# A change to a kernel

A Trainium2 kernel in raw Bass. Each change is traced through the code before it is run; then its result is given, and at the end why.

## The inputs

From the reference program:

~~~python
kernel_name = 'mk_metaformer_d4_conv_nchw256_r4_b543c5'
~~~

The reference program's inputs, by name, type and shape:

~~~text
x: float32 [8, 64, 32, 32]
L0_conv_bn_gamma: float32 [64]
L0_conv_bn_beta: float32 [64]
L0_conv_wk: float32 [64, 64]
L0_conv_bk: float32 [64]
L0_conv_wq: float32 [64, 64]
L0_conv_bq: float32 [64]
L0_conv_wv: float32 [64, 64]
L0_conv_bv: float32 [64]
L0_conv_w_fc1: float32 [2, 2]
L0_conv_b_fc1: float32 [2]
L0_conv_w_fc2: float32 [2, 2]
L0_conv_b_fc2: float32 [2]
L0_conv_w_se: float32 [2]
L0_conv_b_se: float32 []
L0_conv_w_rep: float32 [64, 64]
L0_conv_b_rep: float32 [64]
L0_ffn_gate_w: float32 [64, 16]
L0_ffn_gate_b: float32 [16]
L0_ffn_w1: float32 [16, 64, 128]
L0_ffn_w2: float32 [16, 64, 128]
L0_ffn_w3: float32 [16, 128, 64]
L1_conv_w1: float32 [16, 64]
L1_conv_w2: float32 [64, 16]
L1_conv_w_exp: float32 [8, 16]
L1_conv_weight: float32 [8, 64, 64, 3, 3]
L1_ffn_Wg: float32 [64, 8]
L1_ffn_bg: float32 [8]
L1_ffn_W1: float32 [8, 64, 256]
L1_ffn_b1: float32 [8, 256]
L1_ffn_W2: float32 [8, 256, 64]
L1_ffn_b2: float32 [8, 64]
L2_conv_conv_w: float32 [16, 64]
L2_conv_conv_b: float32 [16]
L2_conv_conv_k_w: float32 []
L2_conv_conv_k_b: float32 []
L2_conv_conv_k2_w: float32 []
L2_conv_conv_k2_b: float32 []
L2_conv_conv_kernel_w: float32 [25]
L2_conv_conv_kernel_b: float32 [25]
L2_conv_conv_kernel2_w: float32 [9]
L2_conv_conv_kernel2_b: float32 [9]
L2_conv_fuse_w: float32 [32, 16]
L2_conv_fuse_b: float32 [32]
L2_conv_adap_b: float32 [16]
L2_conv_atrous_b: float32 [16]
L2_ffn_Wg: float32 [64, 8]
L2_ffn_bg: float32 [8]
L2_ffn_W1: float32 [8, 64, 256]
L2_ffn_b1: float32 [8, 256]
L2_ffn_W2: float32 [8, 256, 64]
L2_ffn_b2: float32 [8, 64]
L3_conv_offset_w: float32 [18, 64, 3, 3]
L3_conv_offset_b: float32 [18]
L3_conv_deform_w: float32 [64, 64, 3, 3]
L3_conv_gn_gamma: float32 [64]
L3_conv_gn_beta: float32 [64]
L3_ffn_gate_w: float32 [64, 16]
L3_ffn_gate_b: float32 [16]
L3_ffn_w1: float32 [16, 64, 128]
L3_ffn_w2: float32 [16, 64, 128]
L3_ffn_w3: float32 [16, 128, 64]
~~~

## The kernel

This version passes the check below. Parts that the changes do not touch are left out, as marked.

~~~python
from contextlib import ExitStack
import numpy as np
import concourse.bass as bass
from concourse import mybir
ALU = mybir.AluOpType
ACT = mybir.ActivationFunctionType
F32 = mybir.dt.float32
F32R = mybir.dt.float32r
AX = mybir.AxisListType
P = 128
B, C, H, W = 8, 64, 32, 32
HALVES = 2
IMAGES = B // HALVES
PIX = H * W
N = IMAGES * PIX
TILES = N // P
BANK = 512
HEADS = 2
HK = C // HEADS
CM = 16
# ... lines 21 to 25 left out
CHUNK = BANK
CHUNKS = N // CHUNK
# ... lines 28 to 33 left out
def keep_awake(k, pe, out, passes):
    for _ in range(passes):
        pe.matmul(out[:, 0:2 * P], k.identity[:], spread(k.identity[:], 1, 2), start=True, stop=True)
def banks(k, start, *shape):
    count = 1
    for size in shape:
        count *= size
    own = k.ps[:, start:start + count, :]
    return own.rearrange("p (a b) c -> p a b c", a=shape[0]) if len(shape) == 2 else own
class Norm:
    PAIRS = CHUNKS // 2
# ... lines 45 to 47 left out
        self.k, self.s, self.eps, self.turn = k, k.ln, eps, turn
        self.chunks, self.pairs = turn * CHUNKS, turn * self.PAIRS
        self.mean, self.var, self.wide = banks(k, 0, 4), k.ps[:, 4, :], banks(k, 5, 2)
    def quarter(self, q):
        return slice(q * self.QUARTER, (q + 1) * self.QUARTER)
# ... lines 53 to 135 left out
def layer_norm(k, turn, eps, loads, router=None, stats=None):
    nc, xn = k.nc, k.xn
# ... lines 138 to 140 left out
    with ExitStack() as ctx:
        if router:
            top_two, w, tokens = router
            raw_pairs = k.mixtures * m.PAIRS
# ... lines 145 to 151 stand in the diff
        def _(sp):
# ... lines 153 to 158 stand in the diff
        def _(pe):
            def loaded(i):
                pe.wait_ge(k.image_loaded[i * CHUNK // PIX], 16 * HALVES)
# ... lines 162 to 212 left out
        def _(act):
# ... lines 214 to 217 left out
            def highs(n):
                for i in (2 * n, 2 * n + 1):
                    act.wait_ge(s.normed, chunks + i + 1)
                    act.copy(tokens[0][:, chunk(i)], xn[:, chunk(i)]).then_inc(g.high, 1)
            def keep_raw(n):
                act.wait_ge(g.raw, raw_pairs + n + 1)
                if n >= 2:
# ... lines 225 to 230 stand in the diff
            m.deviations(act, 2)
            squares(3)
            m.deviations(act, 3)
            if router:
# ... lines 235 to 247 left out
            def _(pool):
                pool.wait_ge(g.w_low, w.pieces)
                for i in range(EARLY):
                    pool.wait_ge(g.high, split_base + i + 1)
                    token_low(k, pool, tokens, i)
# ... lines 253 to 296 left out
class TopTwo:
    PAIRS = CHUNKS // 2
    OPS = 17
    STEPS = 16
# ... lines 301 to 306 left out
        self.logits, self.equal, self.rank = (sb(n, [P, T, m.experts]) for n in ("logits", "equal", "rank"))
        self.one_hot = [sb(f"one_hot{i}", [P, T, m.experts]) for i in range(2)]
        self.best = [sb(f"best{i}", [P, T]) for i in range(2)]
        self.place, self.small = sb("place", [P, T]), sb("small", [P, 4, T])
        self.step = k.mixtures * self.PAIRS * self.STEPS
        self.pairs = k.mixtures * self.PAIRS
    def done(self, pair):
        return (self.pairs + pair + 1) * self.STEPS
    def op(self, dve, pair, j):
        k, E, T = self.k, self.experts, self.tiles
        own = slice(pair * T, (pair + 1) * T)
        i = j // 6
        logits, equal, rank, place = self.logits[:, own, :], self.equal[:, own, :], self.rank[:, own, :], self.place[:, own]
# ... lines 320 to 329 left out
        elif j in (1, 7):
            ins = dve.tensor_tensor(equal, logits, spread(self.best[i][:, own], 2, E), ALU.is_equal)
        elif j in (2, 8):
            ins = dve.tensor_tensor(rank, equal, spread(k.countdown[:, 0:E], 1, T), ALU.mult)
        elif j in (3, 9):
            ins = dve.tensor_reduce(place, rank, AX.X, ALU.max)
        elif j in (4, 10):
# ... lines 337 to 356 left out
        own = slice(pair * self.tiles, (pair + 1) * self.tiles)
        act.wait_ge(self.k.gt.gap, self.pairs + pair + 1)
        act.activation(self.small[:, 1, own], self.small[:, 0, own], ACT.Tanh, scale=-0.5).then_inc(self.k.gt.tanh, 1)
def half(h):
    return slice(h * C, (h + 1) * C)
# ... lines 362 to 369 left out
    for own in pieces:
        pool.tensor_copy(w.high[:, own], w.first[:, own]).then_inc(k.gt.w_high, 1)
    for own in pieces:
# ... lines 373 to 385 left out
        self.k, self.E, self.s, self.top_two = k, E, k.mx, top_two
        self.spread = ctx.enter_context(k.nc.sbuf_tensor(name + "gates", [P, self.SLOTS, CHUNK], F32))
        self.own = k.gate[:, 0:HALVES * TILES * E].rearrange("p (t w) -> p t w", w=HALVES * E)
# ... lines 389 to 419 left out
        place = x[:, chunk(CHUNKS - 1)]
        dve.tensor_tensor(place, place, gated, ALU.add).then_inc(self.s.added.semaphore, 1)
    def wait(self, dve, n):
        self.s.gate[n % self.SLOTS].wait(dve, 16 * HALVES * (n // self.SLOTS + 1))
# ... lines 424 to 455 left out
def mixture_swiglu(k, ctx, w, tokens, top_two, following):
# ... lines 457 to 459 left out
    STEPS = CHUNKS * E
    name = f"mx{k.mixtures}_"
    weights = (w.high, w.low)
    def sb(n, shape):
        return ctx.enter_context(nc.sbuf_tensor(name + n, shape, F32))
    hidden, gated = sb("hidden", [P, HIDDEN, HALVES, CHUNK]), sb("gated", [P, GATED, CHUNK])
# ... lines 466 to 472 stand in the diff
        turns = min(CHUNKS - 1, i + (1 if e > TURN_AT else 0))
# ... lines 474 to 477 left out
    def _(pe):
        def first_layer(n):
# ... lines 480 to 485 stand in the diff
                s.act.wait(pe, n - FIRST + 1)
# ... lines 487 to 560 left out
    def _(dve):
        def multiply(n):
            s.act.wait(dve, n + 1)
            s.second.wait(dve, n + 1)
            halves = HALVES if n % 2 == 0 or n == STEPS - 1 else 1
            own = hidden[:, n % HIDDEN, 0:halves, :]
            dve.tensor_tensor(own, second[:, 0:halves, :], own, ALU.mult).then_inc(s.hidden.semaphore, 1)
# ... lines 568 to 589 left out
        for n in range(0, STEPS, 2):
            if n >= 2:
                multiply(n - 1)
            if n // (2 * E) + 1 < top_two.PAIRS:
                choose(n // (2 * E) + 1, n % (2 * E) // 2)
            multiply(n)
# ... lines 596 to 603 stand in the diff
            following.head_vector(dve)
    @block.gpsimd
    def _(pool):
        def multiply(m):
            s.act.wait(pool, m + 1)
            s.kept.wait(pool, m // 2 + 1)
            own = hidden[:, m % HIDDEN, 1, :]
            pool.tensor_tensor(own, kept[:, m // 2 % KEPT, :], own, ALU.mult).then_inc(s.other.semaphore, 1)
# ... lines 612 to 628 left out
    def _(sp):
        gates.serve(sp, following is None, TURN_AT + 4)
# ... lines 631 to 633 left out
def mixture_gelu(k, ctx, w, tokens, top_two, following):
    nc, x, s = k.nc, k.x, k.mx
    E = GELU.experts
    F = GELU.hidden // P
    BLOCKS, HIDDEN, OUT, GATED = 3, 4, 2, 3
    STEPS = CHUNKS * E
    name = f"mx{k.mixtures}_"
    weights = (w.high, w.low)
    def sb(n, shape):
        return ctx.enter_context(nc.sbuf_tensor(name + n, shape, F32))
# ... lines 644 to 650 stand in the diff
        turns = min(CHUNKS - 1, i + (1 if e > TURN_AT else 0))
# ... lines 652 to 655 left out
    def _(pe):
        def first_layer(n):
# ... lines 658 to 663 stand in the diff
                own = n * F + f
# ... lines 665 to 740 left out
    def _(pool):
        pool.wait_ge(k.gt.step, top_two.done(0))
        for i in range(EARLY, CHUNKS):
            token_low(k, pool, tokens, i)
        for n in range(STEPS - 1):
            s.gated.wait(pool, n + 1)
            if n >= 1:
                s.added.wait(pool, n)
            place = x[:, chunk(n // E)]
            pool.tensor_tensor(place, place, gated[:, n % GATED, :], ALU.add).then_inc(s.added.semaphore, 1)
    @block.sync
    def _(sp):
        gates.serve(sp, following is None, E // 2)
# ... lines 754 to 756 left out
def conv0(k, layer, turn):
    nc, x, xn, s = k.nc, k.x, k.xn, k.c0
    QUADS = HALVES * HEADS
    GROUP = 4
    GROUPS = TILES // GROUP
    with ExitStack() as ctx:
# ... lines 763 to 766 left out
        halves, quads, heads = sb("halves", [P, P]), sb("quads", [P, QUADS]), sb("heads", [P, P])
        gamma, beta, bk, b_rep, b_se = (cols[:, i:i + 1] for i in range(5))
        k.loads += mixture_loads(k, layer, ctx)
        loads = layer_loads(k, [(wk, "c0_wk"), (wqv, "c0_wqv"), (cols, "c0_cols"), (wrep, "c0_wrep"), (fc, "c0_fc"),
# ... lines 771 to 777 stand in the diff
        query = sb("query", [P, N])
# ... lines 779 to 786 left out
# ... lines 787 to 793 stand in the diff
        def _(pe):
# ... lines 795 to 800 stand in the diff
# ... lines 801 to 866 left out
        def _(pool):
            def shift(r):
                pool.wait_ge(s.q_max, r + 1)
                pool.tensor_tensor(q_quarter(r), q_quarter(r), spread(q_max[:, r * 8:(r + 1) * 8, :], 3, HK),
                                   ALU.subtract).then_inc(s.q_shift, 1)
            def soften(r):
                pool.wait_ge(s.q_scale, r + 1)
                pool.tensor_tensor(q_quarter(r), q_quarter(r), spread(q_max[:, r * 8:(r + 1) * 8, :], 3, HK),
                                   ALU.mult).then_inc(s.q_soft, 1)
            split_weights(k, pool)
            for r in range(4):
                shift(r)
            for r in range(4):
                soften(r)
# ... lines 881 to 912 left out
        def _(dve):
            step = [0]
            def done(ins):
                step[0] += 1
                ins.then_inc(s.step, 1)
                dve.wait_ge(s.step, step[0])
# ... lines 919 to 985 left out
            for c in range(N // BANK):
                dve.wait_ge(s.out_ps, c + 1)
                place = x[:, c * BANK:(c + 1) * BANK]
                dve.scalar_tensor_tensor(out=place, in0=ps[:, 6 + c % 2, :], scalar=b_rep, in1=place,
# ... lines 990 to 1036 stand in the diff
    CELL = H // POOL
    CELLS = POOL * POOL
    PAD = W + 2
    HALF = H // 2
    KERNEL = TAPS * C
    RING = 3
    with ExitStack() as ctx:
# ... lines 1044 to 1051 left out
        padded = sb("padded", [P, IMAGES, PAD, PAD])
        row_sum, cells = sb("row_sum", [P, IMAGES * H * POOL]), sb("cells", [P, IMAGES * CELLS])
        total, squeezed = sb("total", [P, IMAGES]), sb("squeezed", [HALVES * RED, IMAGES])
# ... lines 1055 to 1058 left out
        kernel = sb("kernel", [P, IMAGES, KERNEL])
# ... lines 1060 to 1067 stand in the diff
            pool.wait_ge(s.kernel, IMAGES)
            split_weights(k, pool)
        @block.scalar
# ... lines 1071 to 1076 stand in the diff
                           scale=1.0 / PIX).then_inc(s.squeezed, 1)
            act.wait_ge(s.logit, 1)
            act.activation(routing[:], expert[:], ACT.Sigmoid).then_inc(s.routing, 1)
            following.head_scalar(act)
        @block.tensor
        def _(pe):
# ... lines 1083 to 1101 left out
            pe.wait_ge(s.added, 2 * HALVES * 3)
            following.head_tensor(pe, lambda i: pe.wait_ge(s.added, 2 * HALVES * (i // 2 + 1)))
        @block.vector
        def _(dve):
            step = [0]
            def done(ins):
# ... lines 1108 to 1113 stand in the diff
            dve.tensor_reduce(total[:], cells[:].rearrange("p (j c) -> p j c", c=CELLS), AX.X,
                              ALU.add).then_inc(s.total, 1)
# ... lines 1116 to 1118 left out
            dve.wait_ge(k.fetched_sem, k.fetched)
# ... lines 1120 to 1147 left out
def conv2(k, layer, turn):
    nc, x, xn, s = k.nc, k.x, k.xn, k.c2
    K, TAPS, A, ATAPS = 5, 25, 3, 9
    ON_TENSOR = 6
    PAD = W + 4
    Q = HALVES * CM
    HALF = H // 2
    with ExitStack() as ctx:
# ... lines 1156 to 1164 left out
        total, g = sb("total", [P, IMAGES]), sb("g", [P, 1])
        taps, raw = sb("taps", [P, TAPS + ATAPS]), sb("raw", [P, TAPS + ATAPS])
        f = sb("f", [P, PAD, PAD])
        near, bias = sb("near", [P, H, W]), sb("bias", [P, 1])
# ... lines 1169 to 1171 left out
        by_near = sb("by_near", [P, ON_TENSOR + ATAPS, P])
# ... lines 1173 to 1194 stand in the diff
            pe.wait_ge(s.f, 2)
            pe.wait_ge(s.bias, 1)
# ... lines 1197 to 1203 left out
            for c in range(2):
# ... lines 1205 to 1207 left out
                for t, a in shared:
                    pe.wait_ge(s.by_both, a + 1)
                    every_image(c, by_both[:, a, :], view(t), False, False)
                pe.wait_ge(s.near, len(summed))
                every_image(c, fuse[:, 0, :], near, False, True).then_inc(s.out_ps, 1)
# ... lines 1213 to 1220 stand in the diff
            act.wait_ge(s.cleared, 1)
# ... lines 1222 to 1228 stand in the diff
            act.wait_ge(s.g_ps, 1)
            act.activation(g[:], g_ps[:, 0:1], ACT.Relu, bias=conv_b, scale=1.0 / PIX).then_inc(s.g, 1)
            act.wait_ge(s.taps, 1)
            for i, t in enumerate(streamed + [t for t, _ in shared]):
                act.activation(by_near[:, i, :], fuse[:, 0, :], ACT.Copy,
                               scale=taps[:, t:t + 1]).then_inc(s.by_near, 1)
            following.head_scalar(act)
        @block.gpsimd
        def _(pool):
            pool.memset(f[:], 0.0).then_inc(s.cleared, 1)
            split_weights(k, pool)
        @block.vector
        def _(dve):
            step = [0]
            def done(ins):
# ... lines 1244 to 1251 stand in the diff
                scalars = 2 * (TAPS + ATAPS) + (0 if o == 0 else 2)
# ... lines 1253 to 1255 left out
                                         row[:, scalars + 1:scalars + 2], ALU.mult, ALU.add)
# ... lines 1257 to 1263 stand in the diff
                else:
                    dve.wait_ge(s.near, i)
                    ins = dve.scalar_tensor_tensor(out=near[:], in0=view(t), scalar=taps[:, t:t + 1], in1=near[:],
                                                   op0=ALU.mult, op1=ALU.add)
                ins.then_inc(s.near, 1)
# ... lines 1269 to 1282 left out
TAPS = 9
# ... lines 1284 to 1288 left out
def conv3(k, layer, turn):
    nc, x, xn, s = k.nc, k.x, k.xn, k.c3
    GN = 2
    PAD = W + 2
    HALF = H // 2
    with ExitStack() as ctx:
        def sb(name, shape, dt=F32):
            return ctx.enter_context(nc.sbuf_tensor("c3_" + name, shape, dt))
        w_off, cols = sb("w_off", [P, TAPS, P // 4]), sb("cols", [P, 3])
# ... lines 1298 to 1301 left out
        off_b, gn_gamma, gn_beta = (cols[:, i:i + 1] for i in range(3))
        coords = sb("coords", [P, TILES, 4 * TAPS])
        flag = sb("flag", [1, 2], mybir.dt.int32)
        start_at_one(k, k.c3_rest.all)
        with ExitStack() as early:
            loads += mixture_loads(k, layer, early)
# ... lines 1308 to 1324 stand in the diff
                sp.sem_inc(semaphore, 1)
def offsets(k, PAD, HALF, w_off, off_b, coords, flag):
    nc, xn, s = k.nc, k.xn, k.c3
    OWN, ROUNDS, QUARTERS, WIDTH = 2 * TAPS, 2, 4, P // 4
    with ExitStack() as ctx:
        padded = ctx.enter_context(nc.sbuf_tensor("c3_padded", [P, IMAGES, PAD, PAD], F32))
        off = ctx.enter_context(nc.sbuf_tensor("c3_off", [P, ROUNDS, HALVES, BANK], F32))
# ... lines 1332 to 1338 stand in the diff
            return padded[:, j, 1:1 + H, 1:1 + W]
        def quarter(c):
            return slice(c * WIDTH, (c + 1) * WIDTH)
        @block.gpsimd
        def _(pool):
            pool.memset(padded[:, :, 0:PAD:PAD - 1, :], 0.0).then_inc(s.cleared, 1)
            pool.memset(padded[:, :, 1:PAD - 1, 0:PAD:PAD - 1], 0.0).then_inc(s.cleared, 1)
            split_weights(k, pool)
        @block.scalar
        def _(act):
            for j in range(0, IMAGES, 2):
                act.copy(inner(j), image(j)).then_inc(s.high, 1)
            act.wait_ge(k.fetched_sem, k.fetched)
            for r in range(ROUNDS):
                act.wait_ge(s.off_ps, r + 1)
                for h in range(HALVES):
                    act.activation(off[:, r, h, :], ps[:, r, h, :], ACT.Identity, bias=off_b).then_inc(s.off, 1)
        @block.tensor
        def _(pe):
            pe.wait_ge(k.fetched_sem, k.fetched)
            pe.wait_ge(s.cleared, 2)
            for r in range(ROUNDS):
                pe.wait_ge(s.high, r + 1)
                pe.wait_ge(s.padded, r + 1)
                for t in range(TAPS):
                    for c in range(QUARTERS):
                        j, y = 2 * r + c // 2, c % 2 * HALF + t // 3
                        for h in range(HALVES):
                            last = pe.matmul(ps[quarter(c), r, h, :], w_off[half(h), t, :],
                                             padded[half(h), j, y:y + HALF, t % 3:t % 3 + W],
                                             start=(t == 0), stop=(t == TAPS - 1))
                last.then_inc(s.off_ps, 1)
            for r in range(ROUNDS):
                for h in range(HALVES):
                    pe.wait_ge(s.off, HALVES * r + h + 1)
                    for q in range(CHUNK_TILES):
                        last = pe.transpose(turned[:, r, h, q * P:(q + 1) * P], off[:, r, h, q * P:(q + 1) * P],
                                            k.identity[:])
                    last.then_inc(s.turned, 1)
            pe.wait_ge(s.reach, 1)
            pe.transpose(ps[0:1, 0, 0, 0:P], reach[:, 2:3], k.identity[:]).then_inc(s.reach_ps, 1)
        @block.vector
        def _(dve):
            step = [0]
            def done(ins):
                step[0] += 1
                ins.then_inc(s.step, 1)
                dve.wait_ge(s.step, step[0])
            for j in range(1, IMAGES, 2):
                dve.tensor_copy(inner(j), image(j)).then_inc(s.padded, 1)
            rows = coords[:].rearrange("p t (n c) -> p t n c", c=2)[:, :, :, 0]
            for r in range(ROUNDS):
                for h in range(HALVES):
                    dve.wait_ge(s.turned, HALVES * r + h + 1)
                    own = coords[:, r * QUARTERS * CHUNK_TILES:(r + 1) * QUARTERS * CHUNK_TILES, h * OWN:(h + 1) * OWN]
# ... lines 1394 to 1397 left out
            dve.tensor_reduce(reach[:, 0:1], rows, AX.XY, ALU.max)
            done(dve.tensor_reduce(reach[:, 1:2], rows, AX.XY, ALU.min))
            dve.scalar_tensor_tensor(out=reach[:, 2:3], in0=reach[:, 1:2], scalar=-1.0, in1=reach[:, 0:1],
                                     op0=ALU.mult, op1=ALU.max).then_inc(s.reach, 1)
            dve.wait_ge(s.reach_ps, 1)
            done(dve.tensor_reduce(most[:, 0:1], ps[0:1, 0, 0, 0:P], AX.X, ALU.max))
            done(dve.tensor_scalar(most[:, 1:2], most[:, 0:1], float(REACH), None, ALU.is_ge))
            dve.tensor_copy(flag[:, 0:1], most[:, 1:2])
def sample_near(k, w_deform, coords, base, ints, y):
    nc, xn, s = k.nc, k.xn, k.c3_near
# ... lines 1408 to 1422 left out
        turned, values_ps, acc = banks(k, 0, BANKS), banks(k, BANKS, HALVES), banks(k, BANKS + HALVES, 2)
        block = ctx.enter_context(nc.Block(no_gpsimd_drain=True))
# ... lines 1425 to 1547 left out
        def _(pool):
            pool.wait_ge(s.position, 1)
            for i in range(ITEMS):
                tile, h = i // HALVES, i % HALVES
                if i >= SLOTS:
                    pool.wait_ge(s.hats, i - SLOTS + 1)
                own = position[:, tile, h * 2 * TAPS:(h + 1) * 2 * TAPS].rearrange("p (t c) -> p t c", c=2)
                start = H - REACH
                pool.tensor_tensor(dist[:, i % SLOTS, :, 0:W], spread(own[:, :, 1], 2, W),
                                   spread(ints[:, H:H + W], 1, TAPS), ALU.subtract)
                pool.tensor_tensor(dist[:, i % SLOTS, :, W:W + ROWS], spread(own[:, :, 0], 2, ROWS),
                                   spread(ints[:, start:start + ROWS], 1, TAPS), ALU.subtract).then_inc(s.dist, 1)
# ... lines 1560 to 1600 left out
def sample_rest(k, blocks, w_deform, coords, base, ints, y, flag):
    nc, xn, s, name = k.nc, k.xn, k.c3_rest, "rest"
# ... lines 1603 to 1606 left out
    ITEMS, STEPS, SUMS, VALUES = len(items), len(items) * G, HALVES * QTILES, XTILES * G
# ... lines 1608 to 1621 left out
        turned, sum_ps = banks(k, 0, 2, TAP_GROUP), banks(k, 2 * TAP_GROUP, 2)
        block = ctx.enter_context(nc.Block(no_gpsimd_drain=True))
# ... lines 1624 to 1675 left out
        def _(act):
            def body(j):
                act.wait_ge(s.used, 1 + j * STEPS)
                for v in range(VALUES):
                    q, g = v // G, v % G
                    act.wait_ge(s.values_ps, 1 + j * VALUES + v + 1)
                    act.copy(values[:, q, g, :], sum_ps[:, v % 2, 0:HALVES * VCOLS]).then_inc(s.values, 1)
                for n in range(STEPS):
                    q0, q1 = items[n // G][2:]
                    width = (q1 - q0 + 1) * P
                    act.wait_ge(s.turned, 1 + j * STEPS + n + 1)
                    act.wait_ge(s.used, 1 + j * STEPS + max(n - 1, 0))
                    act.copy(matrix[:, n % 2, :, 0:width], turned[:, n % 2, :, 0:width]).then_inc(s.matrix, 1)
            run(act, body)
        @block.gpsimd
        def _(pool):
            def body(j):
                pool.wait_ge(s.position, 1 + j + 1)
                for i, (ty, h, q0, q1) in enumerate(items):
                    pool.wait_ge(s.hats, 1 + j * ITEMS + max(i - 1, 0))
                    own = position[:, ty, h * 2 * TAPS:(h + 1) * 2 * TAPS].rearrange("p (t c) -> p t c", c=2)
                    rows = (q1 - q0 + 1) * TILE_ROWS
                    start = H + (q0 - ty) * TILE_ROWS - REACH
                    pool.tensor_tensor(dist[:, i % 2, :, 0:W], spread(own[:, :, 1], 2, W),
                                       spread(ints[:, H:H + W], 1, TAPS), ALU.subtract)
                    pool.tensor_tensor(dist[:, i % 2, :, W:W + rows], spread(own[:, :, 0], 2, rows),
                                       spread(ints[:, start:start + rows], 1, TAPS),
                                       ALU.subtract).then_inc(s.dist, 1)
            run(pool, body)
# ... lines 1705 to 1758 left out
def group_norm(k, y, pairs, gamma, beta, following):
    nc, x, s = k.nc, k.x, k.c3
    STATS = PIX // BANK
    with ExitStack() as ctx:
        def sb(name, shape):
            return ctx.enter_context(nc.sbuf_tensor("gn_" + name, shape, F32))
# ... lines 1765 to 1771 stand in the diff
            pe.matmul(mean_ps, pairs[:], own[:, :, 0:2], start=True, stop=True).then_inc(s.group, 1)
            following.head_tensor(pe, lambda i: pe.wait_ge(s.added, i // 2 + 1))
        @block.scalar
        def _(act):
            act.wait_ge(s.neg_var, 1)
            act.activation(group[:, 3], group[:, 2], ACT.Sqrt, bias=k.eps[1e-5][:], scale=-1.0).then_inc(s.dev, 1)
            act.wait_ge(s.affine, 1)
            for j in range(IMAGES):
                act.activation(y[:, j * PIX:(j + 1) * PIX], y[:, j * PIX:(j + 1) * PIX], ACT.Relu,
                               bias=group[:, 6, j:j + 1], scale=group[:, 5, j:j + 1]).then_inc(s.relu, 1)
            following.head_scalar(act)
        @block.vector
        def _(dve):
            step = [k.c3_steps]
            def done(ins):
                step[0] += 1
                ins.then_inc(s.gn_step, 1)
                dve.wait_ge(s.gn_step, step[0])
# ... lines 1790 to 1806 left out
            dve.tensor_scalar(group[:, 6], group[:, 4], -1.0, beta, ALU.mult, ALU.add).then_inc(s.affine, 1)
            for j in range(IMAGES):
                dve.wait_ge(s.relu, j + 1)
# ... lines 1810 to 1815 stand in the diff
                     k.ins["x"][h * IMAGES + j]).then_inc(k.image_loaded[j], 16)
# ... lines 1817 to 1823 stand in the diff
            load_image(k, sp, 0)
            for to, name in ((k.averages, "averages"), (k.spreading, "spreading")):
                sp.dma_start(to[:], k.ins[name]).then_inc(k.constants, 16)
            k.constants_all = 16 * 3
# ... lines 1828 to 1834 stand in the diff
def layer_loads(k, copies, rows):
    k.fetched += 16 * (len(copies) + len(rows))
    loads = [(to[:], k.ins[name], k.fetched_sem) for to, name in copies]
    loads += [(to[:], k.ins[name].partition_broadcast(P), k.fetched_sem) for to, name in rows]
# ... lines 1839 to 1843 left out
    w, ins = k.w, k.ins
# ... lines 1845 to 1848 left out
    w.high, w.low = (room[:, 0:2 * P * E] for room in w.parts)
    w.router = w.router_room[:]
# ... lines 1851 to 1869 left out
        top_two = TopTwo(k, ctx, m)
# ... lines 1871 to 1885 left out
        self.dev = new("ln_dev")
        self.scale = new("ln_scale")
        self.wide = new("ln_wide")
        self.normed = new("ln_normed")
# ... lines 1890 to 1893 left out
        self.turned = new("gt_turned")
        self.logits = new("gt_logits")
        self.gap = new("gt_gap")
        self.tanh = new("gt_tanh")
        self.step = new("gt_step")
        self.high = new("gt_high")
# ... lines 1900 to 1905 left out
    def wait(self, engine, count):
        engine.wait_ge(self.semaphore, self.base + count)
class MixtureSignals:
    def __init__(self, new):
        self.turned = Counted(new("mx_turned"))
# ... lines 1911 to 1921 left out
        self.added = Counted(new("mx_added"))
class BatchNormSignals:
    def __init__(self, new):
# ... lines 1925 to 1930 stand in the diff
# ... lines 1931 to 1944 left out
        self.turned = new("c0_turned")
# ... lines 1946 to 1949 left out
        self.out_ps = new("c0_out_ps")
        self.added = new("c0_added")
        self.step = new("c0_step")
# ... lines 1953 to 1955 left out
        self.padded = new("c1_padded")
# ... lines 1957 to 1960 left out
        self.total = new("c1_total")
        self.kernel = new("c1_kernel")
        self.out_ps = new("c1_out_ps")
        self.added = new("c1_added")
        self.step = new("c1_step")
# ... lines 1966 to 1968 left out
        self.f_ps = new("c2_f_ps")
        self.f = new("c2_f")
        self.total = new("c2_total")
        self.g_ps = new("c2_g_ps")
        self.g = new("c2_g")
        self.taps = new("c2_taps")
        self.other_total = new("c2_other_total")
        self.bias_ps = new("c2_bias_ps")
        self.bias = new("c2_bias")
        self.by_near = new("c2_by_near")
        self.by_both = new("c2_by_both")
        self.near = new("c2_near")
        self.out_ps = new("c2_out_ps")
        self.added = new("c2_added")
        self.step = new("c2_step")
# ... lines 1984 to 1986 left out
        self.padded = new("c3_padded")
        self.high = new("c3_high")
        self.off_ps = new("c3_off_ps")
        self.off = new("c3_off")
        self.turned = new("c3_turned")
        self.reach = new("c3_reach")
        self.reach_ps = new("c3_reach_ps")
        self.step = new("c3_step")
        self.own = new("c3_own")
        self.group = new("c3_group")
        self.neg_var = new("c3_neg_var")
        self.dev = new("c3_dev")
        self.affine = new("c3_affine")
        self.relu = new("c3_relu")
        self.added = new("c3_added")
# ... lines 2002 to 2010 left out
        self.turned = new("near_turned")
# ... lines 2012 to 2026 left out
        self.turned = new(f"{name}_turned")
# ... lines 2028 to 2032 left out
def build(nc, ins, out, plan):
    with ExitStack() as ctx:
        def sb(name, shape, dt=F32):
            return ctx.enter_context(nc.sbuf_tensor(name, shape, dt))
        def new(name):
            return ctx.enter_context(nc.semaphore(name))
        k = Network()
        k.nc, k.ins, k.out = nc, ins, out
        k.x = sb("x", [P, N])
        k.xn = sb("xn", [P, N])
# ... lines 2043 to 2045 left out
        k.identity = sb("identity", [P, P])
# ... lines 2047 to 2050 left out
        k.dev, k.scale = (k.gate[:, i * CHUNK:(i + 1) * CHUNK].rearrange("p (r c) -> p r c", r=2) for i in range(2))
# ... lines 2052 to 2058 stand in the diff
        k.gt = GateSignals(new)
        k.mx = MixtureSignals(new)
        k.w = Weights()
        k.w.parts = [sb(f"w_{part}", [P, 2 * P * SWIGLU.experts], F32R) for part in ("high", "low")]
# ... lines 2063 to 2070 left out
        k.mixtures = 0
        k.fetched_sem = ctx.enter_context(nc.semaphore("fetched"))
        k.fetched = 0
        k.bn = BatchNormSignals(new)
        k.c0 = Conv0Signals(new)
        k.c1 = Conv1Signals(new)
        k.c2 = Conv2Signals(new)
# ... lines 2078 to 2083 stand in the diff
        turn = 0
        for place, (what, layer) in enumerate(plan):
            if what == "ffn":
                ffn(k, layer, turn, last_layer=(place == len(plan) - 1))
# ... lines 2088 to 2093 stand in the diff
    def diagonal(a):
# ... lines 2095 to 2119 left out
    c["halves"] = np.tile(np.eye(C, dtype=np.float32) / HALVES, (HALVES, HALVES))
# ... lines 2121 to 2136 left out
    near, far = np.concatenate([fw, np.zeros_like(fw)], axis=1), np.concatenate([np.zeros_like(fw), fw], axis=1)
# ... lines 2138 to 2142 left out
    off_b = f(p + "offset_b")
# ... lines 2144 to 2177 left out
    ins = {name: nc.dram_tensor(f"in_{name}", a.shape, mybir.dt.from_np(a.dtype), kind="ExternalInput").ap()
           for name, a in arrays.items()}
# ... lines 2180 to 2183 left out
~~~

## The check

Each version is built for the chip and then run in the instruction-level simulator with its race detector on. The run must end, and the outputs must be finite and agree with the reference within bounds. A version can fail by a data race, a semaphore race, a deadlock, NaN or inf, wrong values, a read of memory that it has not written, or a refusal by the build. The simulator fills memory that was never written with NaN and refuses most reads of bytes that still belong to an earlier tile.

## Change 1, to the kernel above

~~~diff
--- before.py
+++ after.py
@@ -145,7 +145,7 @@
             raw_bank = k.ps[:, 7, :]
             kept = ctx.enter_context(nc.sbuf_tensor(f"ln{turn}_kept", [P, 2, COLS], F32))
             split_base = k.mixtures * CHUNKS
-        block = ctx.enter_context(nc.Block(no_gpsimd_drain=True))
+        block = k.block
         def raw_of(n):
             return raw_bank if n % 2 == 0 else m.mean[:, 2, :]
         @block.sync
@@ -153,6 +153,8 @@
             if turn == 0:
                 for j in range(1, IMAGES):
                     load_image(k, sp, j)
+            elif not router:
+                k.mx.added.wait(sp, 0)
             for to, source, semaphore in loads:
                 sp.dma_start(to, source).then_inc(semaphore, 16)
         @block.tensor
@@ -225,6 +227,7 @@
                     act.wait_ge(g.turned, raw_pairs + n - 1)
                 act.copy(kept[:, n % 2, :], raw_of(n)[:, 0:COLS]).then_inc(g.raw_kept, 1)
             if turn == 0:
+                act.wait_ge(k.eps_set, len(k.eps))
                 m.head_scalar(act)
             m.deviations(act, 1)
             squares(2)
@@ -466,7 +469,7 @@
     first, second, out = banks(k, 0, FIRST, HALVES), banks(k, 4, HALVES), banks(k, 6, OUT)
     kept = sb("kept", [P, KEPT, CHUNK])
     gates = Gates(k, ctx, E, name, top_two)
-    block = ctx.enter_context(nc.Block(no_gpsimd_drain=True))
+    block = k.block
     TURN_AT, SQUASH_AT = 9, 17
     def slot(n):
         i, e = n // E, n % E
@@ -480,6 +483,7 @@
             e = n % E
             if n == 0:
                 pe.wait_ge(k.gt.w_low, k.w.pieces)
+                pe.wait_ge(k.gt.logits, top_two.PAIRS * (k.mixtures + 1))
             if e == 0:
                 pe.wait_ge(k.gt.low, lows(k, n // E))
             if n >= FIRST:
@@ -596,8 +600,8 @@
             if n >= 2:
                 gate(n - 2)
                 gate(n - 1)
+        multiply(STEPS - 1)
         gate(STEPS - 2)
-        multiply(STEPS - 1)
         gate(STEPS - 1)
         gates.add_last(dve, x, gated[:, (STEPS - 1) % GATED, :])
         if following:
@@ -644,7 +648,7 @@
     hidden, gated = sb("hidden", [P, HIDDEN, F, HALVES, CHUNK]), sb("gated", [P, GATED, CHUNK])
     first, out = banks(k, 0, BLOCKS, HALVES), banks(k, 6, OUT)
     gates = Gates(k, ctx, E, name, top_two)
-    block = ctx.enter_context(nc.Block(no_gpsimd_drain=True))
+    block = k.block
     TURN_AT, SQUASH_AT = 3, 9
     def slot(n):
         i, e = n // E, n % E
@@ -658,6 +662,7 @@
             e = n % E
             if n == 0:
                 pe.wait_ge(k.gt.w_low, k.w.pieces)
+                pe.wait_ge(k.gt.logits, top_two.PAIRS * (k.mixtures + 1))
             if e == 0:
                 pe.wait_ge(k.gt.low, lows(k, n // E))
             for f in range(F):
@@ -771,7 +776,7 @@
                   (halves, "halves"), (quads, "quads"), (heads, "heads")], [(bqv, "c0_bqv")])
         stats = sb("stats", [P, N // BANK, 6])
         layer_norm(k, turn, 1e-6, loads, stats=stats)
-        batch_norm(k, stats, halves, gamma, beta)
+        batch_norm(k, ctx, stats, halves, gamma, beta)
         key = sb("key", [P, N])
         qv = sb("qv", [P, TILES, 2 * P])
         key_t = sb("key_t", [P, TILES, P])
@@ -787,7 +792,7 @@
         ps = k.ps
         following = Norm(k, turn + 1, 1e-5)
         key_ps = ps[:, 0:2, :]
-        block = ctx.enter_context(nc.Block(no_gpsimd_drain=True))
+        block = k.block
         def q_quarter(r):
             return qv[:, r * 8:(r + 1) * 8, 0:P].rearrange("p t (g c) -> p t g c", c=HK)
         @block.tensor
@@ -795,6 +800,8 @@
             for c in range(N // BANK):
                 if c >= 2:
                     pe.wait_ge(s.key, c - 1)
+                if c % 2 == 0:
+                    pe.wait_ge(k.bn.scaled, c // 2 + 1)
                 pe.matmul(ps[:, c % 2, :], wk[:], xn[:, c * BANK:(c + 1) * BANK],
                           start=True, stop=True).then_inc(s.key_ps, 1)
             def turn(g, source):
@@ -990,47 +997,48 @@
                                          op0=ALU.add, op1=ALU.add).then_inc(s.added, 1)
             following.head_vector(dve)
     return turn + 1
-def batch_norm(k, stats, halves, gamma, beta):
+def batch_norm(k, ctx, stats, halves, gamma, beta):
     nc, xn, s = k.nc, k.xn, k.bn
-    with ExitStack() as ctx:
-        own = ctx.enter_context(nc.sbuf_tensor("bn_own", [P, 4], F32))
-        both = ctx.enter_context(nc.sbuf_tensor("bn_both", [P, 8], F32))
-        ps = k.ps[:, 0, 0:2]
-        awake = k.ps[:, 1, :]
-        block = ctx.enter_context(nc.Block(no_gpsimd_drain=True))
-        @block.tensor
-        def _(pe):
-            pe.wait_ge(s.own, 1)
-            pe.wait_ge(k.fetched_sem, k.fetched)
-            pe.matmul(ps, halves[:], own[:, 0:2], start=True, stop=True).then_inc(s.both, 1)
-            keep_awake(k, pe, awake, 4)
-        @block.scalar
-        def _(act):
-            act.wait_ge(s.neg_var, 1)
-            act.activation(both[:, 3:4], both[:, 2:3], ACT.Sqrt, bias=k.eps[1e-5][:],
-                           scale=-1.0).then_inc(s.dev, 1)
-        @block.vector
-        def _(dve):
-            step = [0]
-            def done(ins):
-                step[0] += 1
-                ins.then_inc(s.step, 1)
-                dve.wait_ge(s.step, step[0])
-            dve.wait_ge(k.fetched_sem, k.fetched)
-            done(dve.bn_aggr(own[:, 2:4], stats[:]))
-            dve.tensor_copy(own[:, 0:1], own[:, 2:3])
-            dve.scalar_tensor_tensor(out=own[:, 1:2], in0=own[:, 2:3], scalar=own[:, 2:3], in1=own[:, 3:4],
-                                     op0=ALU.mult, op1=ALU.add).then_inc(s.own, 1)
-            dve.wait_ge(s.both, 1)
-            done(dve.tensor_copy(both[:, 0:2], ps))
-            dve.scalar_tensor_tensor(out=both[:, 2:3], in0=both[:, 0:1], scalar=both[:, 0:1], in1=both[:, 1:2],
-                                     op0=ALU.mult, op1=ALU.subtract).then_inc(s.neg_var, 1)
-            dve.wait_ge(s.dev, 1)
-            done(dve.reciprocal(both[:, 4:5], both[:, 3:4]))
-            done(dve.tensor_tensor(both[:, 5:6], both[:, 4:5], gamma, ALU.mult))
-            done(dve.tensor_tensor(both[:, 6:7], both[:, 0:1], both[:, 5:6], ALU.mult))
-            done(dve.tensor_tensor(both[:, 7:8], beta, both[:, 6:7], ALU.subtract))
-            dve.tensor_scalar(xn[:], xn[:], both[:, 5:6], both[:, 7:8], ALU.mult, ALU.add)
+    own = ctx.enter_context(nc.sbuf_tensor("bn_own", [P, 4], F32))
+    both = ctx.enter_context(nc.sbuf_tensor("bn_both", [P, 8], F32))
+    ps = k.ps[:, 0, 0:2]
+    awake = k.ps[:, 1, :]
+    block = k.block
+    @block.tensor
+    def _(pe):
+        pe.wait_ge(s.own, 1)
+        pe.wait_ge(k.fetched_sem, k.fetched)
+        pe.matmul(ps, halves[:], own[:, 0:2], start=True, stop=True).then_inc(s.both, 1)
+        keep_awake(k, pe, awake, 4)
+    @block.scalar
+    def _(act):
+        act.wait_ge(s.neg_var, 1)
+        act.activation(both[:, 3:4], both[:, 2:3], ACT.Sqrt, bias=k.eps[1e-5][:],
+                       scale=-1.0).then_inc(s.dev, 1)
+    @block.vector
+    def _(dve):
+        step = [0]
+        def done(ins):
+            step[0] += 1
+            ins.then_inc(s.step, 1)
+            dve.wait_ge(s.step, step[0])
+        dve.wait_ge(k.fetched_sem, k.fetched)
+        done(dve.bn_aggr(own[:, 2:4], stats[:]))
+        dve.tensor_copy(own[:, 0:1], own[:, 2:3])
+        dve.scalar_tensor_tensor(out=own[:, 1:2], in0=own[:, 2:3], scalar=own[:, 2:3], in1=own[:, 3:4],
+                                 op0=ALU.mult, op1=ALU.add).then_inc(s.own, 1)
+        dve.wait_ge(s.both, 1)
+        done(dve.tensor_copy(both[:, 0:2], ps))
+        dve.scalar_tensor_tensor(out=both[:, 2:3], in0=both[:, 0:1], scalar=both[:, 0:1], in1=both[:, 1:2],
+                                 op0=ALU.mult, op1=ALU.subtract).then_inc(s.neg_var, 1)
+        dve.wait_ge(s.dev, 1)
+        done(dve.reciprocal(both[:, 4:5], both[:, 3:4]))
+        done(dve.tensor_tensor(both[:, 5:6], both[:, 4:5], gamma, ALU.mult))
+        done(dve.tensor_tensor(both[:, 6:7], both[:, 0:1], both[:, 5:6], ALU.mult))
+        done(dve.tensor_tensor(both[:, 7:8], beta, both[:, 6:7], ALU.subtract))
+        for j in range(IMAGES):
+            image = xn[:, j * PIX:(j + 1) * PIX]
+            dve.tensor_scalar(image, image, both[:, 5:6], both[:, 7:8], ALU.mult, ALU.add).then_inc(s.scaled, 1)
 def conv1(k, layer, turn):
     nc, x, xn, s = k.nc, k.x, k.xn, k.c1
     EXPERTS, RED, POOL, TAPS = 8, 16, 4, 9
@@ -1060,8 +1068,9 @@
         ps = [banks(k, b, HALVES) for b in (6, 0, 2)]
         tiny = k.ps[:, 4, :]
         following = Norm(k, turn + 1, 1e-5)
-        block = ctx.enter_context(nc.Block(no_gpsimd_drain=True))
+        block = k.block
         image = xn[:].rearrange("p (j y x) -> p j y x", j=IMAGES, y=H)
+        normed = turn * CHUNKS
         @block.gpsimd
         def _(pool):
             pool.memset(padded[:], 0.0).then_inc(s.cleared, 1)
@@ -1071,6 +1080,7 @@
         def _(act):
             act.wait_ge(s.cleared, 1)
             for j in range(IMAGES):
+                act.wait_ge(k.ln.normed, normed + 2 * (j + 1))
                 act.copy(padded[:, j, 1:1 + H, 1:1 + W], image[:, j]).then_inc(s.padded, 1)
             act.wait_ge(s.small_ps, 1)
             act.activation(squeezed[:], tiny[0:HALVES * RED, 0:IMAGES], ACT.Relu,
@@ -1108,6 +1118,7 @@
                 step[0] += 1
                 ins.then_inc(s.step, 1)
                 dve.wait_ge(s.step, step[0])
+            dve.wait_ge(k.ln.normed, normed + CHUNKS)
             done(dve.tensor_reduce(row_sum[:], xn[:].rearrange("p (n x) -> p n x", x=CELL), AX.X, ALU.add))
             done(dve.tensor_reduce(cells[:].rearrange("p (j q) -> p j q", q=POOL),
                                    row_sum[:].rearrange("p (j y q) -> p j q y", y=CELL, q=POOL), AX.X, ALU.add))
@@ -1173,22 +1184,25 @@
         by_both = sb("by_both", [P, ATAPS, P])
         out_ps = banks(k, 0, 2, IMAGES)
         following = Norm(k, turn + 1, 1e-5)
-        f_ps, g_ps, bias_ps = out_ps[:, 1, 0:2, :], out_ps[:, 1, 2, :], out_ps[:, 1, 3, :]
-        block = ctx.enter_context(nc.Block(no_gpsimd_drain=True))
+        f_ps, g_ps, bias_ps = (out_ps[:, 1, 3, :], out_ps[:, 1, 2, :]), out_ps[:, 1, 0, :], out_ps[:, 1, 1, :]
+        block = k.block
+        normed = turn * CHUNKS
         def view(t):
             return f[:, t // K:t // K + H, t % K:t % K + W]
         @block.tensor
         def _(pe):
             pe.wait_ge(k.fetched_sem, k.fetched)
-            for c in range(2):
-                for j in range(IMAGES):
-                    last = pe.matmul(f_ps[j * Q:(j + 1) * Q, c, :], w[:],
+            for j in range(IMAGES):
+                pe.wait_ge(k.ln.normed, normed + max(2 * (j + 1), CHUNKS - 2))
+                for c in range(2):
+                    last = pe.matmul(f_ps[c][j * Q:(j + 1) * Q, :], w[:],
                                      xn[:, j * PIX + c * BANK:j * PIX + (c + 1) * BANK], start=True, stop=True)
-                last.then_inc(s.f_ps, 1)
+                    if j == IMAGES - 1:
+                        last.then_inc(s.f_ps, 1)
             pe.matmul(bias_ps[:, 0:1], fuse[0:Q, 0, :], adap_b[0:Q], start=True, stop=False)
             pe.matmul(bias_ps[:, 0:1], fuse[0:Q, 1, :], atrous_b[0:Q], start=False, stop=True).then_inc(s.bias_ps, 1)
             pe.wait_ge(s.total, 1)
-            pe.wait_ge(s.other_total, IMAGES // 2)
+            pe.wait_ge(s.other_total, IMAGES - 1)
             for j in range(IMAGES):
                 last = pe.matmul(g_ps[j * Q:(j + 1) * Q, 0:1], w[:], total[:, j:j + 1], start=True, stop=True)
             last.then_inc(s.g_ps, 1)
@@ -1213,8 +1227,10 @@
             following.head_tensor(pe, lambda i: pe.wait_ge(s.added, i % 2 * IMAGES + i // 2 + 1))
         @block.scalar
         def _(act):
-            for j in range(IMAGES // 2):
-                scratch = (near[:].rearrange("p y x -> p (y x)"), by_both[:].rearrange("p t c -> p (t c)"))[j]
+            for j in range(IMAGES - 1):
+                scratch = (near[:].rearrange("p y x -> p (y x)"), by_both[:].rearrange("p t c -> p (t c)"),
+                           by_near[:].rearrange("p t c -> p (t c)"))[j]
+                act.wait_ge(k.ln.normed, normed + 2 * (j + 1))
                 act.activation(scratch[:, 0:PIX], xn[:, j * PIX:(j + 1) * PIX], ACT.Copy,
                                accum_out=total[:, j:j + 1]).then_inc(s.other_total, 1)
             act.wait_ge(k.fetched_sem, k.fetched)
@@ -1222,7 +1238,7 @@
             for c in range(2):
                 act.wait_ge(s.f_ps, c + 1)
                 act.activation(f[:, 2 + c * HALF:2 + (c + 1) * HALF, 2:2 + W],
-                               f_ps[:, c, :].rearrange("p (y x) -> p y x", x=W), ACT.Relu,
+                               f_ps[c].rearrange("p (y x) -> p y x", x=W), ACT.Relu,
                                bias=conv_b).then_inc(s.f, 1)
             act.wait_ge(s.bias_ps, 1)
             act.activation(bias[:], bias_ps[:, 0:1], ACT.Identity, bias=fuse_b).then_inc(s.bias, 1)
@@ -1244,8 +1260,8 @@
                 step[0] += 1
                 ins.then_inc(s.step, 1)
                 dve.wait_ge(s.step, step[0])
-            dve.tensor_reduce(total[:, IMAGES // 2:IMAGES], xn[:, N // 2:N].rearrange("p (j n) -> p j n", n=PIX), AX.X,
-                              ALU.add).then_inc(s.total, 1)
+            dve.wait_ge(k.ln.normed, normed + CHUNKS)
+            dve.tensor_reduce(total[:, IMAGES - 1:IMAGES], xn[:, N - PIX:N], AX.X, ALU.add).then_inc(s.total, 1)
             dve.wait_ge(k.fetched_sem, k.fetched)
             dve.wait_ge(s.g, 1)
             for o, n, b in ((0, TAPS, 0), (TAPS, ATAPS, 2 * TAPS)):
@@ -1257,7 +1273,7 @@
             last.then_inc(s.taps, 1)
             dve.wait_ge(s.taps, 1)
             dve.wait_ge(s.f, 2)
-            dve.wait_ge(s.other_total, IMAGES // 2)
+            dve.wait_ge(s.other_total, IMAGES - 1)
             for i, t in enumerate(summed):
                 if i == 0:
                     ins = dve.tensor_scalar(near[:], view(t), taps[:, t:t + 1], None, ALU.mult)
@@ -1308,17 +1324,19 @@
             layer_norm(k, turn, 1e-6, loads)
             offsets(k, PAD, HALF, w_off, off_b, coords, flag)
         y = sb("y", [P, N])
+        k.part.close()
         sample_near(k, w_deform, coords, base, ints, y)
         rest = {}
         for ty in range(QTILES):
             rest[ty] = [(a, min(a + 2, end)) for start, end in ((0, ty - 1), (ty + 2, XTILES - 1))
                         for a in range(start, end + 1, 3)]
         sample_rest(k, rest, w_deform, coords, base, ints, y, flag)
+        open_part(k)
         group_norm(k, y, pairs, gn_gamma, gn_beta, Norm(k, turn + 1, 1e-5))
     return turn + 1
 def start_at_one(k, semaphores):
     with ExitStack() as ctx:
-        block = ctx.enter_context(k.nc.Block(no_gpsimd_drain=True))
+        block = k.block
         @block.sync
         def _(sp):
             for semaphore in semaphores:
@@ -1332,7 +1350,7 @@
         reach = ctx.enter_context(nc.sbuf_tensor("c3_reach", [P, 4], F32))
         most = ctx.enter_context(nc.sbuf_tensor("c3_most", [1, 4], F32))
         ps, turned = banks(k, 0, ROUNDS, HALVES), banks(k, 4, ROUNDS, HALVES)
-        block = ctx.enter_context(nc.Block(no_gpsimd_drain=True))
+        block = k.block
         def image(j):
             return xn[:, j * PIX:(j + 1) * PIX].rearrange("p (y x) -> p y x", x=W)
         def inner(j):
@@ -1765,7 +1783,7 @@
         stats, own = sb("stats", [P, IMAGES * STATS, 6]), sb("own", [P, IMAGES, 4])
         group = sb("group", [P, 7, IMAGES])
         mean_ps = k.ps[:, 7, 0:2 * IMAGES].rearrange("p (j c) -> p j c", c=2)
-        block = ctx.enter_context(nc.Block(no_gpsimd_drain=True))
+        block = k.block
         @block.tensor
         def _(pe):
             pe.wait_ge(s.own, 1)
@@ -1810,6 +1828,8 @@
                 place = x[:, j * PIX:(j + 1) * PIX]
                 dve.tensor_tensor(place, place, y[:, j * PIX:(j + 1) * PIX], ALU.add).then_inc(s.added, 1)
             following.head_vector(dve)
+def open_part(k):
+    k.block = k.part.enter_context(k.nc.Block(no_gpsimd_drain=True))
 def load_image(k, sp, j):
     for h in range(HALVES):
         sp.dma_start(k.x[h * C:(h + 1) * C, j * PIX:(j + 1) * PIX],
@@ -1817,7 +1837,7 @@
 def load_first(k):
     nc = k.nc
     with ExitStack() as ctx:
-        block = ctx.enter_context(nc.Block(no_gpsimd_drain=True))
+        block = k.block
         @block.sync
         def _(sp):
             sp.dma_start(k.centring[:], k.ins["centring"]).then_inc(k.constants, 16)
@@ -1828,7 +1848,7 @@
         @block.vector
         def _(dve):
             for eps, place in k.eps.items():
-                dve.memset(place[:], eps)
+                dve.memset(place[:], eps).then_inc(k.eps_set, 1)
 def store_image(k, sp, j):
     for h in range(HALVES):
         sp.dma_start(k.out[h * IMAGES + j], k.x[h * C:(h + 1) * C, j * PIX:(j + 1) * PIX]).then_inc(k.stored, 16)
@@ -1925,6 +1945,7 @@
         self.stats = new("bn_stats")
         self.own = new("bn_own")
         self.both = new("bn_both")
+        self.scaled = new("bn_scaled")
         self.neg_var = new("bn_neg_var")
         self.dev = new("bn_dev")
         self.step = new("bn_step")
@@ -2052,7 +2073,7 @@
         k.ps = ctx.enter_context(nc.psum_tensor("ps", [P, 8, BANK], F32))
         k.countdown = sb("countdown", [P, SWIGLU.experts])
         k.eps = {e: sb(f"eps{i}", [P, 1]) for i, e in enumerate((1e-5, 1e-6))}
-        k.constants, k.more_constants = new("constants"), new("more_constants")
+        k.constants, k.more_constants, k.eps_set = new("constants"), new("more_constants"), new("eps_set")
         k.image_loaded = [new(f"image{j}_loaded") for j in range(IMAGES)]
         k.stored = ctx.enter_context(nc.semaphore("stored"))
         k.ln = LayerNormSignals(new)
@@ -2078,6 +2099,8 @@
         k.c3 = Conv3Signals(new)
         k.c3_steps = 0
         k.c3_near, k.c3_rest = NearSignals(new), SampleSignals(new, "rest")
+        k.part = ctx.enter_context(ExitStack())
+        open_part(k)
         load_first(k)
         k.loads = [(k.identity[:], ins["identity"], k.more_constants),
                    (k.countdown[:], ins["countdown"], k.more_constants)]
@@ -2088,6 +2111,7 @@
                 turn += 1
             else:
                 turn = what(k, layer, turn)
+        k.part.close()
 def lay_out(inputs):
     f = lambda n: np.ascontiguousarray(inputs[n])
     stack = lambda a: np.concatenate([a, a], axis=0)
~~~

### Trace

1. Hunks in order.
- `layer_norm`: own block becomes `k.block`; sync gains `k.mx.added.wait(sp, 0)` without a router; ACT gains a wait on `eps_set` at turn 0.
- `mixture_swiglu`: shared block; PE waits on `gt.logits`; `multiply(STEPS - 1)` moves ahead of `gate(STEPS - 2)`.
- `mixture_gelu`: shared block and the same PE wait.
- `conv0`: `batch_norm` takes the caller's `ctx`; PE waits on `bn.scaled`.
- `batch_norm`: one write of `xn` becomes four, each counted.
- `conv1`: ACT and DVE wait on `ln.normed`.
- `conv2`: `f_ps` moves to banks 7 and 6, `g_ps` to 4, `bias_ps` to 5; ACT totals three images, DVE one.
- `conv3`: `k.part.close()` before `sample_near`, `open_part(k)` before `group_norm`; `start_at_one`, `offsets` and `group_norm` share blocks.
- `load_first`: counted memsets. `build`: the part is opened and closed.

2. What the removed blocks supplied: an end at which engines met, which helped names allocated later to reuse bytes safely. Every reuse inside the shared block now needs its own order, here a chain of semaphores.

3. `eps_set`. `dve.memset(place[:], eps).then_inc(k.eps_set, 1)` runs for two entries, so the count is 2. ACT waits `len(k.eps)` = 2 before `m.head_scalar(act)` and `m.deviations(act, 1)`. Later ACT readers in `batch_norm` and `group_norm` follow on that queue. Closed by that wait.

4. Loads of a later layer. Could a DMA overwrite mixture tensors still in use? `k.mx.added.wait(sp, 0)` waits for `base + 0`. The final add carries `.then_inc(self.s.added.semaphore, 1)` in `add_last`, and consumes the last `gated`, which depends on the last output matmul. The base update is in left-out lines; if it covers the finished mixture, loads begin after it. Router turns skip this wait, but their load list is not printed.

5. Batch norm. CHUNKS = 8, IMAGES = 4. DVE increments `scaled` to 1, 2, 3, 4. PE at c = 0, 2, 4, 6 waits for 1, 2, 3, 4, and chunks c and c+1 are exactly image c // 2. Middle trip c = 4 reads columns 2048 to 2559, image 2, needs 3. Last c = 7 follows the wait for 4. Bank 0: DVE reads `ps` before the first `scaled`, so the first key matmul is ordered. Bank 1: `keep_awake` and the key matmul are both PE, which the Trainium skill describes as starting and completing matmuls in program order.

6. `bn_own` and `bn_both` used to be freed before `key` was placed. With `ctx` passed they stay live, 48 bytes more a partition; no reuse arises. Does `bn_aggr` read `stats` too early? The Vector page warns that the DRAIN after every DVE op does not make a same-engine read-after-write safe. The producer and any wait on `bn_stats` are in omitted layer-norm lines, so this remains unseen and carries some risk.

7. Logits wait. PE in a mixture would overwrite the banks of `first` while DVE still takes logits from PSUM. `pe.wait_ge(k.gt.logits, top_two.PAIRS * (k.mixtures + 1))` gives 4 for mixture 0 and 8 for mixture 1, one per pair if `gt.logits` counts DVE's pairs; its increment is left out. It stands at n == 0, before any first-layer matmul.

8. The reordered tail in SwiGLU. Is there a cycle? `multiply(STEPS - 1)` waits for `s.act` and `s.second` at STEPS. Neither needs `gate(STEPS - 2)` unless PE waits on gated results before its second-layer matmul; `out` has two banks and steps STEPS-4 and STEPS-3 were gated in the loop's last trip. So the two outstanding outputs fit. The printed lines show no cycle. The effect: the gated signal for STEPS-2 now follows `multiply(STEPS - 1)`.

9. Pool in `conv1` starts with `pool.memset(padded[:], 0.0)` and in `conv2` with `pool.memset(f[:], 0.0)`, with no new wait. Do these touch bytes the mixture still uses? In GELU the pool's last wait is `s.gated.wait(pool, n + 1)` with n = STEPS-2, and step STEPS-1 may be in flight. In SwiGLU token reads are finished by that point, if pool takes the corresponding wait. Still live could be the last `hidden`, `gated` and gate spread. `padded` is 4 x 34 x 34 x 4 = 18496 bytes, `f` 5184. Their addresses relative to `hidden` depend on allocations in omitted lines, with token buffers plausibly below. A real exposure that cannot be settled here.

10. `conv1`. ACT copies image j after `normed + 2 * (j + 1)`: 2, 4, 6, 8, matching two chunks an image. DVE waits for 8 before its whole-`xn` reduction. `tiny` is bank 4, used after those reductions; closed by `s.total`.

11. `conv2` totals. ACT runs j = 0, 1, 2 with scratch `near` (1024 columns), `by_both` (1152) and `by_near` (15 x 128 = 1920), each at least `PIX` = 1024. `other_total` reaches 3, and both PE and DVE wait for IMAGES - 1 = 3. DVE writes column 3. `by_near` is rewritten by ACT after `s.taps`, which follows the `g` chain and hence those totals.

12. `conv2` banks. `out_ps[:, 1, ...]` is banks 4 to 7: c = 0 uses 7, c = 1 uses 6. Norm's `wide` is banks 5 and 6, `var` 4. PE waits `max(2 * (j + 1), 6)`: 6, 6, 6, 8. Could bank 6 hold the broadcast for chunk 6 or 7, still unread by DVE at count 6? A plain alternation of chunks over two banks would say yes. The `wide` indexing and its reader are omitted, so alternation is an assumption. `g_ps` and `bias_ps` on 4 and 5 come only after the wait for 8.

13. `f_ps` increments: at j = 3, c = 0 gives 1 and c = 1 gives 2; ACT's waits `c + 1` match. By then PE's matmuls of earlier images in that bank are complete in order.

14. `conv3`. `y` may reuse the bytes of `padded`, but `k.part.close()` ends the shared block before its users. `flag` and `start_at_one` increments are likewise behind it. `open_part` follows sampling, and `group_norm` and later layers attach to the new block. `image(j)` copies in `offsets` have no printed normed wait: ACT runs `act.copy(inner(j), image(j))` at once. `xn` was finished by the preceding layer norm, whose final writer is not printed; the diff adds normed waits in `conv1` and `conv2` but none here. Lines 1332 to 1338 contain no wait either. If `conv3` is in the plan with DVE as the normalising engine, ACT at j = 0 would need chunks 0 and 1 done, and at j = 2 chunks 4 and 5.

15. Does anything printed order ACT in `offsets`? `act.wait_ge(k.fetched_sem, k.fetched)` comes after the copies and concerns DMA. ACT's last norm work, `m.deviations(act, 3)`, precedes normalisation of pair 3, chunks 6 and 7. For j = 2 ACT needs chunks 4 and 5, pair 2, which nothing printed guarantees. `s.cleared` is not waited on by ACT, and would not help. The read of `xn` is then unordered with the normalising write.

16. Weighing. Step 15 is an access pair for which every printed line leaves the order open, where the sister layers received explicit waits. Steps 9 and 12 are possible further races on SBUF and on bank 6. Counts and deadlock checks closed. The forecast is a data race, first likely on `xn` or reused memory between a norm or mixture and the convolution after it; an unseen chain through the omitted norm lines is the main way for it to pass.

Verdict before the run: it fails with a data race (chance of passing: 36 in 100).

### Result

The version failed with a data race.

~~~text
RaceCondition: Single-core race (core 0)
WRITE(xn) without proper synchronization with prior op READ(xn) which is Activation instruction #705, but this WRITE is only synchronized with Activation instructions through #703.
Prior Instruction I-12782 : ACT TensorCopy out=[dt.float32@c3_padded_set+2347:[[4624, 128], [34, 32], [1, 32]]] in=[dt.float32@xn_set+2048:[[4096, 128], [1, 1024]]]  update:S[c3_high]++1
Current Instruction I-12743 : DVE TensorTensor wait:S[ln_wide]>=27 out=[dt.float32@xn_set+2048:[[4096, 128], [1, 512]]] in=[dt.float32@xn_set+2048:[[4096, 128], [1, 512]], dt.float32@ps_set+2560:[[4096, 128], [1, 512]]] op=AluOpType.mult  update:S[ln_normed]++1
~~~

## Trying a fix

Steps 14 and 15 found this. DVE's write of `xn` at 2048, waiting for `ln_wide` 27, is pair 2 of turn 6. ACT's `c3_high` copy of image 2 reads it unordered. DVE's copies need the same `normed` wait.

~~~diff
--- before.py
+++ after.py
@@ -1323,5 +1323,5 @@
             loads += mixture_loads(k, layer, early)
             layer_norm(k, turn, 1e-6, loads)
-            offsets(k, PAD, HALF, w_off, off_b, coords, flag)
+            offsets(k, PAD, HALF, w_off, off_b, coords, flag, turn * CHUNKS)
         y = sb("y", [P, N])
         k.part.close()
@@ -1342,5 +1342,5 @@
             for semaphore in semaphores:
                 sp.sem_inc(semaphore, 1)
-def offsets(k, PAD, HALF, w_off, off_b, coords, flag):
+def offsets(k, PAD, HALF, w_off, off_b, coords, flag, normed):
     nc, xn, s = k.nc, k.xn, k.c3
     OWN, ROUNDS, QUARTERS, WIDTH = 2 * TAPS, 2, 4, P // 4
@@ -1366,4 +1366,5 @@
         def _(act):
             for j in range(0, IMAGES, 2):
+                act.wait_ge(k.ln.normed, normed + 2 * (j + 1))
                 act.copy(inner(j), image(j)).then_inc(s.high, 1)
             act.wait_ge(k.fetched_sem, k.fetched)
@@ -1404,4 +1405,5 @@
                 dve.wait_ge(s.step, step[0])
             for j in range(1, IMAGES, 2):
+                dve.wait_ge(k.ln.normed, normed + 2 * (j + 1))
                 dve.tensor_copy(inner(j), image(j)).then_inc(s.padded, 1)
             rows = coords[:].rearrange("p t (n c) -> p t n c", c=2)[:, :, :, 0]
~~~

ACT now waits for 2 and 6 counts past the turn's base, DVE for 4 and 8, so each copy follows both chunks of its image. The counts match those in `conv1`, and the norm's work is queued earlier, so no cycle appears. PE still waits for both engines' copies. The remaining risk is a race the first one hid, such as the Pool memset over freed mixture bytes or the new block after sampling. Chance of passing: 77 in 100.

The patched version passed the check.

The pass confirms that the added waits close the reported race; the patched version was not run on a chip. This cures the fault: each copy waits for its own image's two chunks, which gives up only the unsafe early start. The DVE wait changed in the same run, so its need is not proven alone. Reading `ln_wide` 27 as pair 2 of turn 6 rests on its left-out increment and on the plan, which is not printed.

## Why change 1 failed

The rule, from the message and the code: when a phase shares its block with the one before it, each of its reads of `xn` must be ordered after the norm's write of the bytes it reads, by a wait on the norm's own count or by another chain that follows that write. With `block = k.block` in both `layer_norm` and `offsets`, ACT falls straight from the norm into its copies. In the first kernel the separate `nc.Block` of each phase kept them apart.

A chip would be harmed too: the Trainium skill's architecture page calls unsynchronised concurrent access by engines a real hazard, and ACT could copy values not yet normalised. Not run on a chip.

The trace in hindsight. The forecast was right. Steps 14 and 15 decided it, and they hold. Step 9 misnames the last wait of Pool in GELU: `s.added.wait(pool, n)` follows `s.gated.wait(pool, n + 1)` in the same trip. That wait does not cover step STEPS-1 either, so the exposure it describes is unchanged.

The result settles two doubts of step 14: `conv3` is in the plan, and DVE does the normalising write. Step 16 still spread the forecast over reused memory as well. Steps 4, 6, 7, 9 and 12 rested on left-out lines. The patch leaves the exposures of steps 9 and 12 (Pool memsets, `conv2` bank 6) as they were, and the simulator raised no race there in the patched version. That clears them for this check, not for a chip. The message puts chunk 4's broadcast in bank 5, consistent with step 12's alternation, but does not show which bank the last pair uses.

To carry over. When phases that each had their own block are merged into one, list the reads of the previous phase's output on each engine and find, for each, a wait or chain whose count covers the bytes it reads; the message names ACT's second copy, not its first. Do the same for each write over bytes that the previous phase may still use. If sister phases gained a wait on the producer's count and one did not, trace that one first.
